# A change to a kernel

A Trainium2 kernel in raw Bass. Each change is traced through the code before it is run; then its result is given, and at the end why.

## The inputs

From the reference program:

~~~python
kernel_name = 'mk_metaformer_d1_conv_nchw384_r4_bbacc4'
~~~

The reference program's inputs, by name, type and shape:

~~~text
x: float32 [4, 96, 56, 56]
L0_conv_xl: float32 [1]
L0_conv_qkv_w: float32 [288, 96]
L0_conv_proj_w: float32 [96, 96]
L0_conv_proj_b: float32 [96]
L0_ffn_gate_w: float32 [96, 4]
L0_ffn_gate_b: float32 [4]
L0_ffn_w1: float32 [4, 96, 384]
L0_ffn_b1: float32 [4, 384]
L0_ffn_w2: float32 [4, 384, 96]
L0_ffn_b2: float32 [4, 96]
~~~

## The kernel

This version passes the check below. Parts that the changes do not touch are left out, as marked.

~~~python
from contextlib import ExitStack
import numpy as np
import concourse.bass as bass
from concourse import mybir
F32 = mybir.dt.float32
F16 = mybir.dt.float16
ALU = mybir.AluOpType
ACT = mybir.ActivationFunctionType
AX = mybir.AxisListType
B, C, H, W = 4, 96, 56, 56
SP = 8
G = H // SP
GP = G + 2
N = G * G
K9 = 3 * GP
PT = 2 * W
TU = SP * W // PT
UT = TU * PT
U = B * G
T = G * TU
IMG = H * W
TOK = B * IMG
HEADS = 8
HD = C // HEADS
E = 4
HID = 4 * C
CH = HID // 128
CB = C + 1
WS = 64.0
BANK = 512
ZONE = 32
NEG = -1.0e30
def constants():
    p = np.arange(128)
    cell = (p % W) // SP + 1
    col = np.arange(GP)
    near = np.where(np.abs(col[None] - cell[:, None]) <= 1, 0.0, NEG)
    mean = (col[None] == cell[:, None]) / float(SP * SP)
    e = np.arange(E)
    below = np.tile((e[None, :] < e[:, None]).reshape(1, E * E), (128, 1))
    rank = np.tile((e - 1.5)[None], (128, 1))
    table = np.concatenate([np.eye(128), np.tile(near, (1, 3)), mean, below, rank], axis=1)
    inner = np.zeros((GP, GP))
    inner[1:-1, 1:-1] = 1.0
    row = np.tile(np.concatenate([inner.reshape(-1), np.zeros(9)]), (1, B))
    return table.astype(np.float32), row.astype(np.float32)
AW = GP * GP + 9
def build(nc, x, xtok, table, inner, wqkv, wproj, bproj, gate_w, gate_b, w1, b1, w2, b2, gates, out):
    with ExitStack() as ctx:
        def sb(name, shape, dt=F32):
            return ctx.enter_context(nc.sbuf_tensor(name, shape, dt))
        def sem(name):
            return ctx.enter_context(nc.semaphore(name))
        tab = sb("tab", [128, table.shape[1]])
        o = 0
        ident = tab[:, 0:128]
        o = 128
        near = tab[:, o:o + K9]
        o += K9
        cellmean = tab[:, o:o + GP]
        o += GP
        below = tab[:, o:o + E * E]
        o += E * E
        rankmax = tab[:, o:o + E]
        ident16 = sb("ident16", [128, 128], F16)
        wqkv_sb = sb("wqkv_sb", [C, 3 * C])
        wproj_sb = sb("wproj_sb", [CB, C])
        gate_hl = sb("gate_hl", [CB, 2 * E], F16)
        w1_hi = sb("w1_hi", [CB, E * HID], F16)
        w1_lo = sb("w1_lo", [CB, E * HID], F16)
        w2_hi = sb("w2_hi", [128, E * CH, C], F16)
        w2_lo = sb("w2_lo", [128, E * CH, C], F16)
        b2_sb = sb("b2_sb", [C, E])
        gate_st = sb("gate_st", [CB, E])
        xt = sb("xt", [PT, 2, T, CB])
        xm = xt[:, 0, :, 0:C]
        x16 = xt[:, 1, :, :].rearrange("p t c -> p (t c)").bitcast(F16)[:, 0:2 * T * C].rearrange(
            "p (t h c) -> p t h c", h=2, c=C)
        st = sb("st", [PT, T, 6])
        mom = sb("mom", [PT, 5, T])
        rstd = sb("rstd", [PT, T])
        minus_half = sb("minus_half", [PT, 1])
        sf = sb("sf", [C, GP * GP])
        aff = sb("aff", [PT, T, K9])
        affs = sb("affs", [PT, 2, T])
        aff16 = sb("aff16", [PT, T, 3 * ZONE], F16)
        affT = sb("affT", [3 * ZONE, TOK], F16)
        sft = sb("sft", [CB, B * N])
        zeros = sb("zeros", [PT, CB])
        sftT = sb("sftT", [N, B, C])
        srec = sb("srec", [N, B])
# ... lines 92 to 95 left out
        vT = sb("vT", [N, B, C])
        xhl = sb("xhl", [CB, 2, TOK], F16)
        ao = sb("ao", [N, B, C])
        aoT = sb("aoT", [CB, B, AW])
        so = sb("so", [3 * ZONE, U, C], F16)
        asm = sb("asm", [N, 3, B * HEADS])
        gl = sb("gl", [PT, T, E])
        gs = sb("gs", [PT, 4, T])
        gc = sb("gc", [PT, T, E * E])
        ga = sb("ga", [PT, 2, T, E])
        gT = sb("gT", [T * E, PT])
        big = sb("big", [128, 8 * CH * UT], F16)
        w1_st = big[0:CB, 0:2 * E * HID].bitcast(F32)
        w2_st = big[:, 2 * E * HID:2 * E * HID + 2 * E * CH * C].bitcast(F32)
        prob = big[0:N, 0:2 * B * HEADS * N].bitcast(F32).rearrange("p (b h n) -> p b h n", b=B, h=HEADS)
        probT = big[0:N, 2 * B * HEADS * N:4 * B * HEADS * N].bitcast(F32).rearrange(
            "p (b h n) -> p b h n", b=B, h=HEADS)
        HW_ = CH * UT
        h32 = [big[:, 2 * i * HW_:2 * (i + 1) * HW_].bitcast(F32).rearrange("p (c n) -> p c n", c=CH)
               for i in range(2)]
        hh = [big[:, (4 + i) * HW_:(5 + i) * HW_].rearrange("p (c n) -> p c n", c=CH) for i in range(2)]
        hl = [big[:, (6 + i) * HW_:(7 + i) * HW_].rearrange("p (c n) -> p c n", c=CH) for i in range(2)]
        gb = [sb(f"gb{i}", [C, E, UT]) for i in range(3)]
        res = [sb(f"res{i}", [C, UT]) for i in range(3)]
        acc = [sb(f"acc{i}", [C, UT]) for i in range(2)]
        ps = ctx.enter_context(nc.psum_tensor("ps", [128, 8, BANK], F32))
        names = """consts_in xt_in0 xt_in1 xm_in0 xm_in1 init_done pool_init weights_ready split_step
            moments_ready rstd_ready xn_ready sf_done sf_ready xnC_done xnC_ready
            logits_done shifted exp_ready aff_ready aff_hi aff_lo sft_done sft_ready affT_done affT_ready
            attn_pe attn_dve attn_act attn_step so_hi so_lo norm1_step norm3_step
            side_done side_read x2_ready x2_hi x2_lo xhl_ready gate_shifted gate_exp gate_ready gT_copied gates_out
            z_done hh_ready h_ready hl_ready y_done y_read sum_done unit_in0 unit_in1 unit_in2
            out_stored0 out_stored1 out_stored2""".split()
        S = {n: sem(n) for n in names}
        N_CONST = 11
        block = ctx.enter_context(nc.Block())
        def rowcols(b, r):
            return bass.ds(b * IMG + r * UT, UT)
        SIDE, Y = 7, 6
        PIX, MEAN, SCALE, TURN, GATE, GT = 2, 9, 11, 13, 20, 26
        early = {PIX + r: ("pix", r) for r in range(G)} | {TURN + r: ("turn", r) for r in range(G)}
        early |= {GATE: ("gate", 0), GT: ("gT", 0)}
        SLOTS = G * E
        CUT = 4
        order = []
        for slot in range(SLOTS):
            if slot in early:
                order.append(early[slot])
            if slot % E == 0:
                order.append(("res", slot // E))
        alone = [v for v in order if v[0] != "res"]
        def visit(b, kind, r):
            if isinstance(b, int) and b == -1:
                return alone.index((kind, r))
            if isinstance(b, int) and b == B - 1:
                return len(alone) + (B - 1) * len(order) + r
            return b * len(order) + (len(alone) + order.index((kind, r)))
        def banks_of(b):
            n = BANK // C
            return (2 * b, range(0, n)), (2 * b + 1, range(n, G))
        def buf(r):
            return r % 2 if r < G - 1 else 2
        def uses(b, r):
            return b * 3 + (r // 2 + 1) if r < G - 1 else b + 1
        @block.sync
        def _(sp):
            def load_phase1(b):
                sp.dma_start(xt[:, b % 2, :, 0:C], xtok[:, b, :, :]).then_inc(S[f"xt_in{b % 2}"], 16)
            load_phase1(0)
            for dst, src in ((tab[:], table), (wqkv_sb[:], wqkv), (wproj_sb[0:C, :], wproj),
                             (wproj_sb[C:CB, :], bproj), (gate_st[0:C, :], gate_w), (gate_st[C:CB, :], gate_b)):
                sp.dma_start(dst, src).then_inc(S["consts_in"], 16)
            load_phase1(1)
            for dst, src in ((w1_st[0:C, :], w1), (w1_st[C:CB, :], b1), (w2_st, w2), (b2_sb[:], b2)):
                sp.dma_start(dst, src).then_inc(S["consts_in"], 16)
            sp.wait_ge(S["init_done"], 1)
            sp.dma_start(aoT[C:CB, :, :], inner.rearrange("o (b n) -> o b n", b=B)).then_inc(S["consts_in"], 16)
            for b in range(2, B):
                sp.wait_ge(S["sft_done"], b - 1)
                load_phase1(b)
            def load_unit(b, r, with_gates=True):
                k_ = buf(r)
                sp.dma_start(res[k_][:], x[:, rowcols(b, r)]).then_inc(S[f"unit_in{k_}"], 16)
                sp.dma_start(gb[k_][:], gates[:, rowcols(b, r)].unsqueeze(0).to_broadcast([C, E, UT])
                             ).then_inc(S[f"unit_in{k_}"], 16)
            def store_unit(b, r):
                k_ = buf(r)
                sp.wait_ge(S["sum_done"], b * SLOTS + ((r + 1) * E + 2))
                sp.dma_start(out[:, rowcols(b, r)], res[k_][:]).then_inc(S[f"out_stored{k_}"], 16)
                sp.wait_ge(S[f"out_stored{k_}"], uses(b, r) * 16)
            sp.wait_ge(S["gates_out"], 16)
            for r in (0, 1, G - 1):
                load_unit(0, r)
            with sp.Fori(0, B - 1) as b:
                for r in range(G):
                    store_unit(b, r)
                    if r < 4:
                        load_unit(b, r + 2)
                    else:
                        if r == 4:
                            sp.wait_ge(S["gates_out"], b * 16 + 32)
                        load_unit(b + 1, r - 4 if r < G - 1 else r)
            for r in range(G):
                store_unit(B - 1, r)
                if r < 4:
                    load_unit(B - 1, r + 2)
        @block.gpsimd
        def _(pool):
            for n, (what, value) in enumerate(((xt[:, :, :, C:CB], 1.0), (minus_half[:], -0.5),
                                               (xhl[C:CB, 0, :], 1.0), (xhl[C:CB, 1, :], 0.0))):
                pool.memset(what, value).then_inc(S["pool_init"], 1)
                pool.wait_ge(S["pool_init"], n + 1)
            def inverse_deviation(n):
                pool.wait_ge(S["moments_ready"], n + 1)
                pool.tensor_tensor(rstd[:], mom[:, 4, :], minus_half[:].to_broadcast([PT, T]),
                                   ALU.pow).then_inc(S["rstd_ready"], 1)
            with pool.Fori(0, B + 1) as n:
                inverse_deviation(n)
            def high_part(img, r):
                pool.wait_ge(S["x2_ready"], img * G + (r + 1))
                pool.tensor_tensor(x16[:, r * TU:(r + 1) * TU, 0, :], xm[:, r * TU:(r + 1) * TU, :],
                                   zeros[:, 0:C].unsqueeze(1).to_broadcast([PT, TU, C]), ALU.add
                                   ).then_inc(S["x2_hi"], 1)
                pool.wait_ge(S["x2_hi"], img * G + (r + 1))
            for r in range(G):
                high_part(0, r)
            def add_experts(b, last):
                for r in range(G):
                    for e in range(E):
                        if not last and r * E + e == MEAN:
                            inverse_deviation(b + (B + 1))
                        if not last and 0 <= r * E + e - SCALE - 1 < G:
                            high_part(b + 1, r * E + e - SCALE - 1)
                        n = b * SLOTS + (r * E + e)
                        pool.wait_ge(S["y_read"], n + 2)
                        pool.wait_ge(S["sum_done"], n + 2)
                        pool.tensor_tensor(res[buf(r)][:], res[buf(r)][:], acc[e % 2][:], ALU.add
                                           ).then_inc(S["sum_done"], 1)
            with pool.Fori(0, B - 1) as b:
                add_experts(b, False)
            add_experts(B - 1, True)
        @block.scalar
        def _(act):
            act.wait_ge(S["init_done"], 1)
            for b in range(B):
                for r in range(G):
                    act.wait_ge(S["xnC_done"], b * G + r + 1)
                    act.copy(xnC[:, r * UT:(r + 1) * UT], ps[0:C, 3 + r % 2, 0:UT]).then_inc(S["xnC_ready"], 1)
                act.wait_ge(S["shifted"], b + 1)
                act.activation(aff[:], aff[:], ACT.Exp, scale=float(C) ** -0.5).then_inc(S["exp_ready"], 1)
                act.wait_ge(S["aff_ready"], b + 1)
                for zone in (0, 2):
                    act.copy(aff16[:, :, zone * ZONE:zone * ZONE + K9], aff[:]).then_inc(S["aff_hi"], 1)
                for r in range(G):
                    act.wait_ge(S["affT_done"], b * G + r + 1)
                    act.copy(affT[:, rowcols(b, r)], ps[0:3 * ZONE, r % 2, 0:UT // 2].bitcast(F16)
                             ).then_inc(S["affT_ready"], 1)
            act.wait_ge(S["attn_pe"], 3)
            act.copy(k.rearrange("p (a h) n -> p a (h n)", h=2), ps[0:HD, 4:8, 0:2 * B * N]
                     ).then_inc(S["attn_act"], 1)
            act.wait_ge(S["attn_dve"], 5)
            act.activation(prob, prob, ACT.Exp, scale=float(HD) ** -0.5).then_inc(S["attn_act"], 1)
            for b in range(B):
                act.wait_ge(S["attn_pe"], 9 + b)
# ... lines 260 to 266 left out
            def side(b, slot, img):
                r = slot - TURN
                if 0 <= r < G:
                    n = visit(b, "turn", r)
                    act.wait_ge(S["side_done"], n + 1)
                    act.copy(xhl[0:C, :, rowcols(img, r)],
                             ps[0:C, SIDE, 0:UT].bitcast(F16).rearrange("p (h n) -> p h n", h=2)
                             ).then_inc(S["side_read"], 1)
                if slot == GATE + 1:
                    act.wait_ge(S["gate_shifted"], img + 1)
                    act.activation(gl[:], gl[:], ACT.Exp, scale=1.0 / WS).then_inc(S["gate_exp"], 1)
                if slot == GT:
                    n = visit(b, "gT", 0)
                    act.wait_ge(S["side_done"], n + 1)
                    act.copy(gT[:], ps[0:T * E, SIDE, 0:PT]).then_inc(S["side_read"], 1)
                    act.wait_ge(S["side_read"], n + 1)
                    act.dma_start(gates[:, bass.ds(img * IMG, IMG)].rearrange("e (t p) -> t e p", p=PT),
                                  gT[:]).then_inc(S["gates_out"], 16)
            def hidden(i, e):
                z = ps[:, CH * (e % 2):CH * (e % 2) + CH, 0:UT]
                act.wait_ge(S["z_done"], i + 1)
                act.wait_ge(S["y_done"], i)
                act.activation(hh[e % 2], z, ACT.Gelu, scale=1.0 / WS).then_inc(S["hh_ready"], 1)
                act.activation(h32[e % 2], z, ACT.Gelu, scale=1.0 / WS).then_inc(S["h_ready"], 1)
            def load_image(img):
                for part, (t0, t1) in enumerate(((0, CUT * TU), (CUT * TU, T))):
                    act.dma_start(xm[:, t0:t1, :], xtok[:, bass.ds(img, 1), t0:t1, :].rearrange(
                        "p o t c -> p (o t) c")).then_inc(S[f"xm_in{part}"], 16)
            act.wait_ge(S["sft_done"], B - 1)
            load_image(0)
            for slot in range(SLOTS):
                side(-1, slot, 0)
            act.wait_ge(S["z_done"], 1)
            act.activation(hh[0], ps[:, 0:CH, 0:UT], ACT.Gelu, scale=1.0 / WS).then_inc(S["hh_ready"], 1)
            act.activation(h32[0], ps[:, 0:CH, 0:UT], ACT.Gelu, scale=1.0 / WS).then_inc(S["h_ready"], 1)
            with act.Fori(0, B - 1) as b:
                act.wait_ge(S["x2_lo"], b * G + G)
# ... lines 304 to 310 left out
        def _(dve):
            class Steps:
                def __init__(self, name):
                    self.sem, self.base, self.n = S[name], 0, 0
                def image(self, b, per):
                    assert self.n in (0, per), self.n
                    self.base, self.n = b * per, 0
                def mark(self, ins):
                    ins.then_inc(self.sem, 1)
                    self.n += 1
                def settle(self):
                    dve.wait_ge(self.sem, self.base + self.n)
                def link(self, ins):
                    self.mark(ins)
                    self.settle()
            s = Steps("split_step")
            s.mark(dve.memset(sf[:], 0.0))
            s.mark(dve.memset(zeros[:], 0.0))
            s.mark(dve.memset(aff16[:], 0.0))
            s.mark(dve.memset(so[:], 0.0))
            for n, (name, start) in enumerate((("y_done", 1), ("y_read", 1), ("h_ready", 1), ("sum_done", 2))):
                dve.memset(asm[:, 0, n:n + 1], 0.0).then_inc(S[name], start)
            s.settle()
            dve.memset(aoT[:], 0.0).then_inc(S["init_done"], 1)
            dve.wait_ge(S["consts_in"], 16 * N_CONST)
            s.mark(dve.tensor_copy(ident16[:], ident))
            for hi, lo, src in ((gate_hl[:, 0:E], gate_hl[:, E:2 * E], gate_st[:]), (w1_hi[:], w1_lo[:], w1_st),
                                (w2_hi[:].rearrange("p a c -> p (a c)"), w2_lo[:].rearrange("p a c -> p (a c)"),
                                 w2_st)):
                s.link(dve.tensor_scalar(hi, src, WS, None, ALU.mult))
                s.mark(dve.scalar_tensor_tensor(out=lo, in0=src, scalar=WS, in1=hi, op0=ALU.mult,
                                                op1=ALU.subtract))
            s.settle()
            dve.tensor_scalar(b2_sb[:], b2_sb[:], WS, None, ALU.mult).then_inc(S["weights_ready"], 1)
            dve.wait_ge(S["weights_ready"], 1)
            dve.wait_ge(S["pool_init"], 4)
            def moments(s, eps):
                me, mo, qe, qo = (st[:, :, i] for i in (1, 4, 2, 5))
                s.mark(dve.tensor_tensor(mom[:, 1, :], me, mo, ALU.subtract))
                s.mark(dve.tensor_tensor(mom[:, 0, :], me, mo, ALU.add))
                s.link(dve.tensor_tensor(mom[:, 2, :], qe, qo, ALU.add))
                s.mark(dve.scalar_tensor_tensor(out=mom[:, 3, :], in0=mom[:, 1, :], scalar=0.25,
                                                in1=mom[:, 1, :], op0=ALU.mult, op1=ALU.mult))
                s.mark(dve.tensor_scalar(mom[:, 0, :], mom[:, 0, :], 0.5, None, ALU.mult))
                s.link(dve.tensor_scalar(mom[:, 2, :], mom[:, 2, :], 1.0 / C, eps, ALU.mult, ALU.add))
                dve.tensor_tensor(mom[:, 4, :], mom[:, 3, :], mom[:, 2, :], ALU.add).then_inc(
                    S["moments_ready"], 1)
            def per_token(v, t0, t1):
                return v[:, t0:t1].unsqueeze(2).to_broadcast([PT, t1 - t0, C])
            def centre(img, r0, r1):
                t0, t1 = r0 * TU, r1 * TU
                return dve.tensor_tensor(img[:, t0:t1, :], img[:, t0:t1, :], per_token(mom[:, 0, :], t0, t1),
                                         ALU.subtract)
            def scale(img, r, ready):
                t0, t1 = r * TU, (r + 1) * TU
                dve.tensor_tensor(img[:, t0:t1, :], img[:, t0:t1, :], per_token(rstd, t0, t1), ALU.mult
                                  ).then_inc(ready, 1)
            s = Steps("norm1_step")
            def image(b):
                return xt[:, b % 2, :, 0:C]
            def statistics(b):
                dve.wait_ge(S[f"xt_in{b % 2}"], 16 * (b // 2 + 1))
                for t in range(T):
                    ins = dve.bn_stats(st[:, t, :], image(b)[:, t, :])
                s.link(ins)
                moments(s, 1e-6)
                s.mark(centre(image(b), 0, G))
            def finish_norm(b):
                s.settle()
                dve.wait_ge(S["rstd_ready"], b + 1)
                for r in range(G):
                    scale(image(b), r, S["xn_ready"])
            statistics(0)
            finish_norm(0)
            for b in range(B):
                dve.wait_ge(S["sf_done"], b + 1)
                dve.tensor_copy(sf[:, GP:GP * (G + 1)], ps[0:C, 2, 0:G * GP]).then_inc(S["sf_ready"], 1)
                if b + 1 < B:
                    statistics(b + 1)
                dve.wait_ge(S["logits_done"], b + 1)
                cut = 4 * TU
                for bank, t0, t1 in ((5, 0, cut), (6, cut, T)):
                    s.mark(dve.tensor_tensor(
                        aff[:, t0:t1, :],
                        ps[0:PT, bank, 0:(t1 - t0) * K9].rearrange("p (t n) -> p t n", n=K9),
                        near[0:PT, :].unsqueeze(1).to_broadcast([PT, t1 - t0, K9]), ALU.add))
                s.settle()
                s.link(dve.tensor_reduce(affs[:, 0, :], aff[:], AX.X, ALU.max))
                dve.tensor_tensor(aff[:], aff[:], affs[:, 0, :].unsqueeze(2).to_broadcast([PT, T, K9]),
                                  ALU.subtract).then_inc(S["shifted"], 1)
                dve.wait_ge(S["exp_ready"], b + 1)
                s.link(dve.tensor_reduce(affs[:, 1, :], aff[:], AX.X, ALU.add))
                s.link(dve.reciprocal(affs[:, 1, :], affs[:, 1, :]))
                dve.tensor_tensor(aff[:], aff[:], affs[:, 1, :].unsqueeze(2).to_broadcast([PT, T, K9]),
                                  ALU.mult).then_inc(S["aff_ready"], 1)
                if b + 1 < B:
                    finish_norm(b + 1)
                dve.wait_ge(S["aff_hi"], b * 2 + 1)
                dve.tensor_tensor(aff16[:, :, ZONE:ZONE + K9], aff[:], aff16[:, :, 0:K9],
                                  ALU.subtract).then_inc(S["aff_lo"], 1)
                dve.wait_ge(S["sft_done"], b + 1)
                dve.tensor_copy(sft[:, bass.ds(b * N, N)].rearrange("p (i j) -> p i j", j=G),
                                ps[0:CB, 7, 0:GP * GP].rearrange("p (i j) -> p i j", j=GP)[:, 1:G + 1, 1:G + 1]
                                ).then_inc(S["sft_ready"], 1)
            s = Steps("attn_step")
            def grid(bank, rows, cols, n):
                return ps[0:rows, bank, 0:n * cols].rearrange("p (b c) -> p b c", b=n)
            dve.wait_ge(S["attn_pe"], 1)
            sT = grid(0, N, CB, B)
            s.link(dve.tensor_scalar(srec[:], sT[:, :, C], 1e-12, None, ALU.add))
            s.link(dve.reciprocal(srec[:], srec[:]))
            dve.tensor_tensor(sftT[:], sT[:, :, 0:C], srec[:].unsqueeze(2).to_broadcast([N, B, C]),
                              ALU.mult).then_inc(S["attn_dve"], 1)
            dve.wait_ge(S["attn_pe"], 2)
            dve.tensor_copy(sfn[:], grid(1, C, N, B)).then_inc(S["attn_dve"], 1)
# ... lines 426 to 432 left out
            def stat(i):
                return asm[:, i, :].rearrange("p (b h) -> p b h", b=B)
            s.link(dve.tensor_reduce(stat(0), sc, AX.X, ALU.max))
            dve.tensor_tensor(prob, sc, stat(0).unsqueeze(3).to_broadcast([N, B, HEADS, N]),
                              ALU.subtract).then_inc(S["attn_dve"], 1)
            dve.wait_ge(S["attn_act"], 2)
            s.link(dve.tensor_reduce(stat(1), prob, AX.X, ALU.add))
            s.link(dve.reciprocal(asm[:, 2, :], asm[:, 1, :]))
            dve.wait_ge(S["attn_pe"], 6)
            dve.tensor_copy(probT.rearrange("p b h n -> p b (h n)"), ps[0:N, 0:4, 0:HEADS * N]
                            ).then_inc(S["attn_dve"], 1)
            dve.wait_ge(S["attn_pe"], 7)
            dve.tensor_tensor(ao[:].rearrange("p b (h d) -> p (b h) d", h=HEADS),
                              ps[0:N, 4, 0:B * C].rearrange("p (g d) -> p g d", d=HD),
                              asm[:, 2, :].unsqueeze(2).to_broadcast([N, B * HEADS, HD]),
                              ALU.mult).then_inc(S["attn_dve"], 1)
            dve.wait_ge(S["attn_pe"], 8)
            for b in range(B):
# ... lines 451 to 463 left out
            PER = 24
            def side_first(b, slot, img):
                r = slot - PIX
                if 0 <= r < G:
                    if r == 0:
                        s.image(img, PER)
                    if r in (0, CUT):
                        dve.wait_ge(S[f"xm_in{r // CUT}"], img * 16 + 16)
                    dve.wait_ge(S["side_done"], visit(b, "pix", r) + 1)
                    rows = xm[:, r * TU:(r + 1) * TU, :]
                    dve.tensor_tensor(rows, rows, ps[0:PT, SIDE, 0:TU * C].rearrange("p (t c) -> p t c", c=C),
                                      ALU.add).then_inc(S["side_read"], 1)
            def side_last(b, slot, img):
# ... lines 477 to 483 left out
                if slot == MEAN:
                    moments(s, 1e-5)
                    dve.wait_ge(S["moments_ready"], img + (B + 1))
                for k_, (r0, r1) in enumerate(((0, 2), (2, 4), (4, G))):
                    if slot == MEAN + k_:
# ... lines 489 to 512 left out
            def over_experts(v):
                return v.unsqueeze(2).to_broadcast([PT, T, E])
            def gate_logits(b, img):
                n = visit(b, "gate", 0)
                dve.wait_ge(S["side_done"], n + 1)
                dve.tensor_reduce(gl[:], ps[0:PT, SIDE, 0:2 * T * E].rearrange("p (t h e) -> p t e h", h=2, e=E),
                                  AX.X, ALU.add).then_inc(S["side_read"], 1)
                dve.wait_ge(S["side_read"], n + 1)
                s.link(dve.tensor_reduce(gs[:, 0, :], gl[:], AX.X, ALU.max))
                dve.tensor_tensor(gl[:], gl[:], over_experts(gs[:, 0, :]), ALU.subtract
                                  ).then_inc(S["gate_shifted"], 1)
            pair = gc[:].rearrange("p t (e j) -> p t e j", e=E)
            def gate_probabilities(img):
                dve.wait_ge(S["gate_exp"], img + 1)
                s.link(dve.tensor_reduce(gs[:, 1, :], gl[:], AX.X, ALU.add))
                s.link(dve.reciprocal(gs[:, 1, :], gs[:, 1, :]))
                s.link(dve.tensor_tensor(gl[:], gl[:], over_experts(gs[:, 1, :]), ALU.mult))
            def gate_pairs():
                s.link(dve.tensor_tensor(pair, gl[:].unsqueeze(2).to_broadcast([PT, T, E, E]),
                                         gl[:].unsqueeze(3).to_broadcast([PT, T, E, E]), ALU.is_ge))
                s.link(dve.tensor_tensor(gc[:], gc[:], below[0:PT, :].unsqueeze(1).to_broadcast([PT, T, E * E]),
                                         ALU.mult))
            def gate_ranks():
                s.mark(dve.tensor_reduce(ga[:, 0, :, :], pair, AX.X, ALU.add))
                s.link(dve.tensor_reduce(ga[:, 1, :, :], gc[:].rearrange("p t (e j) -> p t j e", e=E), AX.X,
                                         ALU.add))
                s.link(dve.tensor_tensor(ga[:, 0, :, :], ga[:, 0, :, :], ga[:, 1, :, :], ALU.subtract))
            def gate_chosen():
                s.link(dve.tensor_tensor(ga[:, 0, :, :], ga[:, 0, :, :],
                                         rankmax[0:PT, :].unsqueeze(1).to_broadcast([PT, T, E]), ALU.is_lt))
                s.link(dve.tensor_tensor(gl[:], gl[:], ga[:, 0, :, :], ALU.mult))
            def gate_weights():
                s.link(dve.tensor_reduce(gs[:, 2, :], gl[:], AX.X, ALU.add))
                s.link(dve.tensor_scalar(gs[:, 2, :], gs[:, 2, :], WS, WS * 1e-9, ALU.mult, ALU.add))
                s.link(dve.reciprocal(gs[:, 2, :], gs[:, 2, :]))
                dve.tensor_tensor(gl[:], gl[:], over_experts(gs[:, 2, :]), ALU.mult
                                  ).then_inc(S["gate_ready"], 1)
            def low_part(i, e):
                dve.wait_ge(S["h_ready"], i + 2)
                dve.tensor_tensor(hl[e % 2], h32[e % 2], hh[e % 2], ALU.subtract).then_inc(S["hl_ready"], 1)
            def residual(b, r):
                dve.wait_ge(S[f"unit_in{buf(r)}"], uses(b, r) * 32)
                dve.wait_ge(S["side_done"], visit(b, "res", r) + 1)
                dve.tensor_tensor(res[buf(r)][:], res[buf(r)][:], ps[0:C, SIDE, 0:UT], ALU.add
                                  ).then_inc(S["side_read"], 1)
            def weigh(i, r, e):
                dve.wait_ge(S["y_done"], i + 2)
                dve.wait_ge(S["sum_done"], i + 1)
                dve.scalar_tensor_tensor(out=acc[e % 2][:], in0=ps[0:C, Y, 0:UT], scalar=b2_sb[:, e:e + 1],
                                         in1=gb[buf(r)][:, e, :], op0=ALU.add, op1=ALU.mult
                                         ).then_inc(S["y_read"], 1)
            def experts(b, last):
# ... lines 565 to 582 left out
            with dve.Fori(0, B - 1) as b:
                experts(b, False)
            s.image(0, PER)
            experts(B - 1, True)
        @block.tensor
        def _(pe):
            pe.wait_ge(S["consts_in"], 16 * N_CONST)
            pe.wait_ge(S["weights_ready"], 1)
            for b in range(B):
                for r in range(G):
                    pe.wait_ge(S["xn_ready"], b * G + r + 1)
                    for j in range(TU):
                        ins = pe.matmul(ps[0:C, 2, r * GP:(r + 1) * GP], xt[:, b % 2, r * TU + j, 0:C],
                                        cellmean[0:PT, :], start=(j == 0), stop=(j == TU - 1))
                    if r == G - 1:
                        ins.then_inc(S["sf_done"], 1)
                    if r >= 2:
                        pe.wait_ge(S["xnC_ready"], b * G + r - 1)
                    for j in range(TU):
                        ins = pe.transpose(ps[0:C, 3 + r % 2, j * PT:(j + 1) * PT],
                                           xt[:, b % 2, r * TU + j, 0:C], ident[0:PT, 0:PT])
                    ins.then_inc(S["xnC_done"], 1)
                pe.wait_ge(S["sf_ready"], b + 1)
                for r in range(G):
                    pe.wait_ge(S["xnC_ready"], b * G + r + 1)
                    for j in range(TU):
                        t = r % 4 * TU + j
                        c0 = r * UT + j * PT
                        ins = pe.matmul(ps[0:PT, 5 + r // 4, t * K9:(t + 1) * K9], xnC[:, c0:c0 + PT],
                                        sf[:, r * GP:r * GP + K9], start=True, stop=True)
                ins.then_inc(S["logits_done"], 1)
                pe.wait_ge(S["aff_ready"], b + 1)
                pe.matmul(ps[0:CB, 7, 0:GP * GP], zeros[:], ident[0:PT, 0:GP * GP], start=True, stop=False,
                          skip_group_check=True)
                for t in range(T):
                    r = t // TU
                    ins = pe.matmul(ps[0:CB, 7, r * GP:r * GP + K9], xt[:, b % 2, t, :], aff[:, t, :],
                                    start=False, stop=(t == T - 1), skip_group_check=True)
                ins.then_inc(S["sft_done"], 1)
                pe.wait_ge(S["aff_hi"], b * 2 + 2)
                pe.wait_ge(S["aff_lo"], b + 1)
                for r in range(G):
                    if r >= 2:
                        pe.wait_ge(S["affT_ready"], b * G + r - 1)
                    for j in range(TU):
                        ins = pe.transpose(ps[0:3 * ZONE, r % 2, j * PT // 2:(j + 1) * PT // 2].bitcast(F16),
                                           aff16[:, r * TU + j, :], ident16[0:PT, 0:PT])
                    ins.then_inc(S["affT_done"], 1)
                pe.wait_ge(S["sft_ready"], b + 1)
                pe.wait_ge(S["affT_ready"], b * G + G)
            for b in range(B):
                ins = pe.transpose(ps[0:N, 0, b * CB:(b + 1) * CB], sft[:, b * N:(b + 1) * N], ident[0:CB, 0:CB])
            ins.then_inc(S["attn_pe"], 1)
            pe.wait_ge(S["attn_dve"], 1)
            for b in range(B):
                ins = pe.transpose(ps[0:C, 1, b * N:(b + 1) * N], sftT[:, b, :], ident[0:N, 0:N])
            ins.then_inc(S["attn_pe"], 1)
            pe.wait_ge(S["attn_dve"], 2)
# ... lines 641 to 660 left out
            for b in range(B):
                for h in range(HEADS):
                    ins = pe.transpose(ps[0:N, b, h * N:(h + 1) * N], prob[:, b, h, :], ident[0:N, 0:N])
            ins.then_inc(S["attn_pe"], 1)
            pe.wait_ge(S["attn_dve"], 6)
# ... lines 666 to 682 left out
            def side(b, slot, img):
                if slot not in early:
                    return
                kind, r = early[slot]
                n = visit(b, kind, r)
                if not isinstance(n, int) or n > 0:
                    pe.wait_ge(S["side_read"], n)
                if kind == "pix":
                    for j in range(TU):
                        ins = pe.matmul(ps[0:PT, SIDE, j * C:(j + 1) * C],
                                        affT[:, bass.ds(img * IMG + (r * UT + j * PT), PT)],
                                        so[:, bass.ds(img * G + r, 1), :].rearrange("p o c -> p (o c)"),
                                        start=True, stop=True)
                elif kind == "turn":
                    pe.wait_ge(S["x2_hi"], img * G + (r + 1))
                    pe.wait_ge(S["x2_lo"], img * G + (r + 1))
                    for half in range(2):
                        for j in range(TU):
                            c0 = (half * UT + j * PT) // 2
                            ins = pe.transpose(ps[0:C, SIDE, c0:c0 + PT // 2].bitcast(F16),
                                               x16[:, r * TU + j, half, :], ident16[0:PT, 0:PT])
                elif kind == "gate":
                    for t in range(T):
                        for half in range(2):
                            ins = pe.matmul(ps[0:PT, SIDE, t * 2 * E:(t + 1) * 2 * E],
                                            xhl[:, half, bass.ds(img * IMG + t * PT, PT)], gate_hl[:],
                                            start=(half == 0), stop=(half == 1))
                else:
                    pe.wait_ge(S["gate_ready"], img + 1)
                    ins = pe.transpose(ps[0:T * E, SIDE, 0:PT], gl[:].rearrange("p t e -> p (t e)"),
                                       ident[0:PT, 0:PT])
                ins.then_inc(S["side_done"], 1)
            def residual(b, r):
                pe.wait_ge(S["side_read"], visit(b, "res", r))
                pe.matmul(ps[0:C, SIDE, 0:UT], so[:, bass.ds(b * G + r, 1), :].rearrange("p o c -> p (o c)"),
                          affT[:, rowcols(b, r)], start=True, stop=True).then_inc(S["side_done"], 1)
            def first_layer(b, r, e):
                for c in range(CH):
                    w0 = e * HID + c * 128
                    for n, (ww, half) in enumerate(((w1_hi, 0), (w1_hi, 1), (w1_lo, 0))):
                        ins = pe.matmul(ps[:, CH * (e % 2) + c, 0:UT], ww[:, w0:w0 + 128],
                                        xhl[:, half, rowcols(b, r)], start=(n == 0), stop=(n == 2))
                ins.then_inc(S["z_done"], 1)
            def second_layer(i, e):
                y = ps[0:C, Y, 0:UT]
                pe.wait_ge(S["y_read"], i + 1)
                pe.wait_ge(S["hh_ready"], i + 1)
                for c in range(CH):
                    pe.matmul(y, w2_hi[:, e * CH + c, :], hh[e % 2][:, c, :], start=(c == 0), stop=False)
                    pe.matmul(y, w2_lo[:, e * CH + c, :], hh[e % 2][:, c, :], start=False, stop=False)
                pe.wait_ge(S["hl_ready"], i + 1)
                for c in range(CH):
                    ins = pe.matmul(y, w2_hi[:, e * CH + c, :], hl[e % 2][:, c, :], start=False,
                                    stop=(c == CH - 1))
                ins.then_inc(S["y_done"], 1)
# ... lines 738 to 758 left out
def kernel(x, L0_conv_xl, L0_conv_qkv_w, L0_conv_proj_w, L0_conv_proj_b, L0_ffn_gate_w, L0_ffn_gate_b, L0_ffn_w1,
# ... lines 760 to 762 left out
    def lay(a):
        return np.ascontiguousarray(np.asarray(a))
# ... lines 765 to 782 left out
    args = [nc.dram_tensor(n, a.shape, mybir.dt.from_np(a.dtype), kind="ExternalInput").ap()
            for n, a in arrays.items()]
    gates = nc.dram_tensor("gates", [E, TOK], F32, kind="Internal").ap()
    out = nc.dram_tensor("out", [C, TOK], F32, kind="ExternalOutput").ap()
# ... lines 787 to 790 left out
~~~

## The check

Each version is built for the chip and then run in the instruction-level simulator with its race detector on. The run must end, and the outputs must be finite and agree with the reference within bounds. A version can fail by a data race, a semaphore race, a deadlock, NaN or inf, wrong values, a read of memory that it has not written, or a refusal by the build. The simulator fills memory that was never written with NaN and refuses most reads of bytes that still belong to an earlier tile.

## Change 1, to the kernel above

~~~diff
--- before.py
+++ after.py
@@ -73,8 +73,8 @@
         b2_sb = sb("b2_sb", [C, E])
         gate_st = sb("gate_st", [CB, E])
         xt = sb("xt", [PT, 2, T, CB])
-        xm = xt[:, 0, :, 0:C]
-        x16 = xt[:, 1, :, :].rearrange("p t c -> p (t c)").bitcast(F16)[:, 0:2 * T * C].rearrange(
+        xm = xt[:, 1, :, 0:C]
+        x16 = xt[:, 0, :, :].rearrange("p t c -> p (t c)").bitcast(F16)[:, 0:2 * T * C].rearrange(
             "p (t h c) -> p t h c", h=2, c=C)
         st = sb("st", [PT, T, 6])
         mom = sb("mom", [PT, 5, T])
@@ -104,12 +104,15 @@
         gc = sb("gc", [PT, T, E * E])
         ga = sb("ga", [PT, 2, T, E])
         gT = sb("gT", [T * E, PT])
-        big = sb("big", [128, 8 * CH * UT], F16)
+        STAGED = 2 * E * (HID + CH * C)
+        big = sb("big", [128, max(8 * CH * UT, STAGED + 2 * T * CB)], F16)
         w1_st = big[0:CB, 0:2 * E * HID].bitcast(F32)
         w2_st = big[:, 2 * E * HID:2 * E * HID + 2 * E * CH * C].bitcast(F32)
         prob = big[0:N, 0:2 * B * HEADS * N].bitcast(F32).rearrange("p (b h n) -> p b h n", b=B, h=HEADS)
         probT = big[0:N, 2 * B * HEADS * N:4 * B * HEADS * N].bitcast(F32).rearrange(
             "p (b h n) -> p b h n", b=B, h=HEADS)
+        images = [xt[:, 0, :, :], xt[:, 1, :, :],
+                  big[0:PT, STAGED:STAGED + 2 * T * CB].bitcast(F32).rearrange("p (t c) -> p t c", c=CB)]
         HW_ = CH * UT
         h32 = [big[:, 2 * i * HW_:2 * (i + 1) * HW_].bitcast(F32).rearrange("p (c n) -> p c n", c=CH)
                for i in range(2)]
@@ -119,7 +122,7 @@
         res = [sb(f"res{i}", [C, UT]) for i in range(3)]
         acc = [sb(f"acc{i}", [C, UT]) for i in range(2)]
         ps = ctx.enter_context(nc.psum_tensor("ps", [128, 8, BANK], F32))
-        names = """consts_in xt_in0 xt_in1 xm_in0 xm_in1 init_done pool_init weights_ready split_step
+        names = """consts_in xa_in0 xa_in1 xa_in2 xb_in0 xb_in1 xb_in2 xm_in0 xm_in1 init_done pool_init weights_ready weights_step zeros_step
             moments_ready rstd_ready xn_ready sf_done sf_ready xnC_done xnC_ready
             logits_done shifted exp_ready aff_ready aff_hi aff_lo sft_done sft_ready affT_done affT_ready
             attn_pe attn_dve attn_act attn_step so_hi so_lo norm1_step norm3_step
@@ -128,6 +131,10 @@
             out_stored0 out_stored1 out_stored2""".split()
         S = {n: sem(n) for n in names}
         N_CONST = 11
+        N_POOL = 5
+        CUT = 4
+        def image(b):
+            return images[b % 3]
         block = ctx.enter_context(nc.Block())
         def rowcols(b, r):
             return bass.ds(b * IMG + r * UT, UT)
@@ -136,7 +143,6 @@
         early = {PIX + r: ("pix", r) for r in range(G)} | {TURN + r: ("turn", r) for r in range(G)}
         early |= {GATE: ("gate", 0), GT: ("gT", 0)}
         SLOTS = G * E
-        CUT = 4
         order = []
         for slot in range(SLOTS):
             if slot in early:
@@ -160,7 +166,9 @@
         @block.sync
         def _(sp):
             def load_phase1(b):
-                sp.dma_start(xt[:, b % 2, :, 0:C], xtok[:, b, :, :]).then_inc(S[f"xt_in{b % 2}"], 16)
+                for part, t0, t1 in (("a", 0, CUT * TU), ("b", CUT * TU, T)):
+                    sp.dma_start(image(b)[:, t0:t1, 0:C], xtok[:, b, t0:t1, :]
+                                 ).then_inc(S[f"x{part}_in{b % 3}"], 16)
             load_phase1(0)
             for dst, src in ((tab[:], table), (wqkv_sb[:], wqkv), (wproj_sb[0:C, :], wproj),
                              (wproj_sb[C:CB, :], bproj), (gate_st[0:C, :], gate_w), (gate_st[C:CB, :], gate_b)):
@@ -170,8 +178,9 @@
                 sp.dma_start(dst, src).then_inc(S["consts_in"], 16)
             sp.wait_ge(S["init_done"], 1)
             sp.dma_start(aoT[C:CB, :, :], inner.rearrange("o (b n) -> o b n", b=B)).then_inc(S["consts_in"], 16)
-            for b in range(2, B):
-                sp.wait_ge(S["sft_done"], b - 1)
+            load_phase1(2)
+            for b in range(3, B):
+                sp.wait_ge(S["sft_done"], b - 2)
                 load_phase1(b)
             def load_unit(b, r, with_gates=True):
                 k_ = buf(r)
@@ -201,8 +210,9 @@
                     load_unit(B - 1, r + 2)
         @block.gpsimd
         def _(pool):
-            for n, (what, value) in enumerate(((xt[:, :, :, C:CB], 1.0), (minus_half[:], -0.5),
-                                               (xhl[C:CB, 0, :], 1.0), (xhl[C:CB, 1, :], 0.0))):
+            for n, (what, value) in enumerate(((minus_half[:], -0.5), (xt[:, :, :, C:CB], 1.0),
+                                               (images[2][:, :, C:CB], 1.0), (xhl[C:CB, 0, :], 1.0),
+                                               (xhl[C:CB, 1, :], 0.0))):
                 pool.memset(what, value).then_inc(S["pool_init"], 1)
                 pool.wait_ge(S["pool_init"], n + 1)
             def inverse_deviation(n):
@@ -237,12 +247,16 @@
         @block.scalar
         def _(act):
             act.wait_ge(S["init_done"], 1)
-            for b in range(B):
+            def channel_major(b):
                 for r in range(G):
                     act.wait_ge(S["xnC_done"], b * G + r + 1)
                     act.copy(xnC[:, r * UT:(r + 1) * UT], ps[0:C, 3 + r % 2, 0:UT]).then_inc(S["xnC_ready"], 1)
+            channel_major(0)
+            for b in range(B):
                 act.wait_ge(S["shifted"], b + 1)
                 act.activation(aff[:], aff[:], ACT.Exp, scale=float(C) ** -0.5).then_inc(S["exp_ready"], 1)
+                if b + 1 < B:
+                    channel_major(b + 1)
                 act.wait_ge(S["aff_ready"], b + 1)
                 for zone in (0, 2):
                     act.copy(aff16[:, :, zone * ZONE:zone * ZONE + K9], aff[:]).then_inc(S["aff_hi"], 1)
@@ -292,7 +306,7 @@
                 for part, (t0, t1) in enumerate(((0, CUT * TU), (CUT * TU, T))):
                     act.dma_start(xm[:, t0:t1, :], xtok[:, bass.ds(img, 1), t0:t1, :].rearrange(
                         "p o t c -> p (o t) c")).then_inc(S[f"xm_in{part}"], 16)
-            act.wait_ge(S["sft_done"], B - 1)
+            act.wait_ge(S["sft_done"], 2)
             load_image(0)
             for slot in range(SLOTS):
                 side(-1, slot, 0)
@@ -323,7 +337,7 @@
                 def link(self, ins):
                     self.mark(ins)
                     self.settle()
-            s = Steps("split_step")
+            s = Steps("zeros_step")
             s.mark(dve.memset(sf[:], 0.0))
             s.mark(dve.memset(zeros[:], 0.0))
             s.mark(dve.memset(aff16[:], 0.0))
@@ -332,18 +346,6 @@
                 dve.memset(asm[:, 0, n:n + 1], 0.0).then_inc(S[name], start)
             s.settle()
             dve.memset(aoT[:], 0.0).then_inc(S["init_done"], 1)
-            dve.wait_ge(S["consts_in"], 16 * N_CONST)
-            s.mark(dve.tensor_copy(ident16[:], ident))
-            for hi, lo, src in ((gate_hl[:, 0:E], gate_hl[:, E:2 * E], gate_st[:]), (w1_hi[:], w1_lo[:], w1_st),
-                                (w2_hi[:].rearrange("p a c -> p (a c)"), w2_lo[:].rearrange("p a c -> p (a c)"),
-                                 w2_st)):
-                s.link(dve.tensor_scalar(hi, src, WS, None, ALU.mult))
-                s.mark(dve.scalar_tensor_tensor(out=lo, in0=src, scalar=WS, in1=hi, op0=ALU.mult,
-                                                op1=ALU.subtract))
-            s.settle()
-            dve.tensor_scalar(b2_sb[:], b2_sb[:], WS, None, ALU.mult).then_inc(S["weights_ready"], 1)
-            dve.wait_ge(S["weights_ready"], 1)
-            dve.wait_ge(S["pool_init"], 4)
             def moments(s, eps):
                 me, mo, qe, qo = (st[:, :, i] for i in (1, 4, 2, 5))
                 s.mark(dve.tensor_tensor(mom[:, 1, :], me, mo, ALU.subtract))
@@ -365,29 +367,48 @@
                 t0, t1 = r * TU, (r + 1) * TU
                 dve.tensor_tensor(img[:, t0:t1, :], img[:, t0:t1, :], per_token(rstd, t0, t1), ALU.mult
                                   ).then_inc(ready, 1)
+            def split_weights():
+                s = Steps("weights_step")
+                dve.wait_ge(S["consts_in"], 16 * N_CONST)
+                s.mark(dve.tensor_copy(ident16[:], ident))
+                for hi, lo, src in ((gate_hl[:, 0:E], gate_hl[:, E:2 * E], gate_st[:]),
+                                    (w1_hi[:], w1_lo[:], w1_st),
+                                    (w2_hi[:].rearrange("p a c -> p (a c)"),
+                                     w2_lo[:].rearrange("p a c -> p (a c)"), w2_st)):
+                    s.link(dve.tensor_scalar(hi, src, WS, None, ALU.mult))
+                    s.mark(dve.scalar_tensor_tensor(out=lo, in0=src, scalar=WS, in1=hi, op0=ALU.mult,
+                                                    op1=ALU.subtract))
+                s.settle()
+                dve.tensor_scalar(b2_sb[:], b2_sb[:], WS, None, ALU.mult).then_inc(S["weights_ready"], 1)
+                dve.wait_ge(S["weights_ready"], 1)
             s = Steps("norm1_step")
-            def image(b):
-                return xt[:, b % 2, :, 0:C]
             def statistics(b):
-                dve.wait_ge(S[f"xt_in{b % 2}"], 16 * (b // 2 + 1))
-                for t in range(T):
-                    ins = dve.bn_stats(st[:, t, :], image(b)[:, t, :])
+                for part, t0, t1 in (("a", 0, CUT * TU), ("b", CUT * TU, T)):
+                    dve.wait_ge(S[f"x{part}_in{b % 3}"], 16 * (b // 3 + 1))
+                    for t in range(t0, t1):
+                        ins = dve.bn_stats(st[:, t, :], image(b)[:, t, 0:C])
                 s.link(ins)
                 moments(s, 1e-6)
-                s.mark(centre(image(b), 0, G))
+                dve.wait_ge(S["moments_ready"], b + 1)
+                s.mark(centre(image(b)[:, :, 0:C], 0, G))
             def finish_norm(b):
                 s.settle()
                 dve.wait_ge(S["rstd_ready"], b + 1)
                 for r in range(G):
-                    scale(image(b), r, S["xn_ready"])
+                    scale(image(b)[:, :, 0:C], r, S["xn_ready"])
+            def grid_ready(b):
+                dve.wait_ge(S["sf_done"], b + 1)
+                dve.tensor_copy(sf[:, GP:GP * (G + 1)], ps[0:C, 2, 0:G * GP]).then_inc(S["sf_ready"], 1)
             statistics(0)
             finish_norm(0)
-            for b in range(B):
-                dve.wait_ge(S["sf_done"], b + 1)
-                dve.tensor_copy(sf[:, GP:GP * (G + 1)], ps[0:C, 2, 0:G * GP]).then_inc(S["sf_ready"], 1)
+            split_weights()
+            grid_ready(0)
+            for b in range(B):
                 if b + 1 < B:
                     statistics(b + 1)
                 dve.wait_ge(S["logits_done"], b + 1)
+                if b > 0:
+                    dve.wait_ge(S["aff_hi"], 2 * b)
                 cut = 4 * TU
                 for bank, t0, t1 in ((5, 0, cut), (6, cut, T)):
                     s.mark(dve.tensor_tensor(
@@ -398,13 +419,16 @@
                 s.link(dve.tensor_reduce(affs[:, 0, :], aff[:], AX.X, ALU.max))
                 dve.tensor_tensor(aff[:], aff[:], affs[:, 0, :].unsqueeze(2).to_broadcast([PT, T, K9]),
                                   ALU.subtract).then_inc(S["shifted"], 1)
+                if b + 1 < B:
+                    finish_norm(b + 1)
                 dve.wait_ge(S["exp_ready"], b + 1)
                 s.link(dve.tensor_reduce(affs[:, 1, :], aff[:], AX.X, ALU.add))
                 s.link(dve.reciprocal(affs[:, 1, :], affs[:, 1, :]))
                 dve.tensor_tensor(aff[:], aff[:], affs[:, 1, :].unsqueeze(2).to_broadcast([PT, T, K9]),
                                   ALU.mult).then_inc(S["aff_ready"], 1)
                 if b + 1 < B:
-                    finish_norm(b + 1)
+                    grid_ready(b + 1)
+                dve.wait_ge(S["aff_ready"], b + 1)
                 dve.wait_ge(S["aff_hi"], b * 2 + 1)
                 dve.tensor_tensor(aff16[:, :, ZONE:ZONE + K9], aff[:], aff16[:, :, 0:K9],
                                   ALU.subtract).then_inc(S["aff_lo"], 1)
@@ -587,21 +611,21 @@
         @block.tensor
         def _(pe):
             pe.wait_ge(S["consts_in"], 16 * N_CONST)
-            pe.wait_ge(S["weights_ready"], 1)
-            for b in range(B):
+            def cells_and_channels(b):
                 for r in range(G):
                     pe.wait_ge(S["xn_ready"], b * G + r + 1)
                     for j in range(TU):
-                        ins = pe.matmul(ps[0:C, 2, r * GP:(r + 1) * GP], xt[:, b % 2, r * TU + j, 0:C],
+                        ins = pe.matmul(ps[0:C, 2, r * GP:(r + 1) * GP], image(b)[:, r * TU + j, 0:C],
                                         cellmean[0:PT, :], start=(j == 0), stop=(j == TU - 1))
                     if r == G - 1:
                         ins.then_inc(S["sf_done"], 1)
-                    if r >= 2:
+                    if b * G + r >= 2:
                         pe.wait_ge(S["xnC_ready"], b * G + r - 1)
                     for j in range(TU):
                         ins = pe.transpose(ps[0:C, 3 + r % 2, j * PT:(j + 1) * PT],
-                                           xt[:, b % 2, r * TU + j, 0:C], ident[0:PT, 0:PT])
+                                           image(b)[:, r * TU + j, 0:C], ident[0:PT, 0:PT])
                     ins.then_inc(S["xnC_done"], 1)
+            def logits(b):
                 pe.wait_ge(S["sf_ready"], b + 1)
                 for r in range(G):
                     pe.wait_ge(S["xnC_ready"], b * G + r + 1)
@@ -611,25 +635,37 @@
                         ins = pe.matmul(ps[0:PT, 5 + r // 4, t * K9:(t + 1) * K9], xnC[:, c0:c0 + PT],
                                         sf[:, r * GP:r * GP + K9], start=True, stop=True)
                 ins.then_inc(S["logits_done"], 1)
+            cells_and_channels(0)
+            logits(0)
+            for b in range(B):
+                if b + 1 < B:
+                    cells_and_channels(b + 1)
                 pe.wait_ge(S["aff_ready"], b + 1)
+                pe.wait_ge(S["pool_init"], N_POOL)
+                if b > 0:
+                    pe.wait_ge(S["sft_ready"], b)
                 pe.matmul(ps[0:CB, 7, 0:GP * GP], zeros[:], ident[0:PT, 0:GP * GP], start=True, stop=False,
                           skip_group_check=True)
                 for t in range(T):
                     r = t // TU
-                    ins = pe.matmul(ps[0:CB, 7, r * GP:r * GP + K9], xt[:, b % 2, t, :], aff[:, t, :],
+                    ins = pe.matmul(ps[0:CB, 7, r * GP:r * GP + K9], image(b)[:, t, :], aff[:, t, :],
                                     start=False, stop=(t == T - 1), skip_group_check=True)
                 ins.then_inc(S["sft_done"], 1)
+                if b + 1 < B:
+                    logits(b + 1)
                 pe.wait_ge(S["aff_hi"], b * 2 + 2)
                 pe.wait_ge(S["aff_lo"], b + 1)
+                if b == 0:
+                    pe.wait_ge(S["weights_ready"], 1)
                 for r in range(G):
-                    if r >= 2:
+                    if b * G + r >= 2:
                         pe.wait_ge(S["affT_ready"], b * G + r - 1)
                     for j in range(TU):
                         ins = pe.transpose(ps[0:3 * ZONE, r % 2, j * PT // 2:(j + 1) * PT // 2].bitcast(F16),
                                            aff16[:, r * TU + j, :], ident16[0:PT, 0:PT])
                     ins.then_inc(S["affT_done"], 1)
-                pe.wait_ge(S["sft_ready"], b + 1)
-                pe.wait_ge(S["affT_ready"], b * G + G)
+            pe.wait_ge(S["sft_ready"], B)
+            pe.wait_ge(S["affT_ready"], B * G)
             for b in range(B):
                 ins = pe.transpose(ps[0:N, 0, b * CB:(b + 1) * CB], sft[:, b * N:(b + 1) * N], ident[0:CB, 0:CB])
             ins.then_inc(S["attn_pe"], 1)
~~~

### Trace

1. Hunks in order.
 - `xm` moves to `xt[:, 1]`, `x16` to `xt[:, 0]`.
 - `big` grows to `max(8*CH*UT, STAGED + 2*T*CB)`; `images` has three buffers, the third inside `big`.
 - Semaphores `xa_in0..2`, `xb_in0..2`, `weights_step`, `zeros_step` replace `xt_in*`, `split_step`; `N_POOL = 5`; `CUT` and `image` move up.
 - Sync: two-part loads; image 2 loads after `init_done`, image 3 after `sft_done >= 1`.
 - Pool: five memsets.
 - Scalar: `channel_major(b + 1)` after exp of b; `load_image(0)` waits `sft_done >= 2`.
 - Vector: weight split after the first norm, `pool_init` wait dropped, `finish_norm` and `grid_ready` of b+1 inside iteration b.
 - Tensor: `cells_and_channels`, `logits`, changed waits on banks 0, 1, 3, 4, 7, end-of-image waits taken out of the loop.

2. Sizes. G=7, GP=9, TU=4, PT=112, UT=448, T=28, CB=97, CH=3, N=49. `8*CH*UT` = 10752. STAGED = 8*(384+288) = 5376, exactly where `w2_st` ends (3072+2304). The third image takes 2*28*97 = 5432, so `big` is 10808 elements, 112 bytes a partition more. The fp32 view has 2716 = 28*97 elements at byte 10752, a multiple of four. The growth is small and the full total cannot be formed because lines 92 to 95 are left out.

3. Does image 2 overlap live data in `big`? Its range is 5376..10808. Staged weights end at 5376. `prob` covers 0..3136 and `probT` 3136..6272, which overlaps. `probT` is written by Vector after `attn_pe >= 6`, and `attn_pe` starts only after Tensor finished every image's `sft` matmuls in order. The hidden buffers come later still. Closed.

4. Image buffers. b=0 and 3 use `xt[:,0]`, 1 uses `xt[:,1]`, 2 uses `big`. Load 3 waits `sft_done >= 1`, counted on image 0's last matmul. All Tensor reads of image 0 (cells, transposes, sft) precede it, and the Trainium skill states that matmuls complete in program order. Semaphore values: `xa_in0` is awaited at 16, then 16*(3//3+1) = 32, and the second DMA is issued only after the first wait was met, so increments cannot mix. Each part has its own semaphore.

5. `xm` at `xt[:,1]` is reloaded after `sft_done >= 2`; image 1 is the only phase-1 user and is finished. `x16` covers `xt[:,0]` including the ones column. It is written after `x2_ready`, past the attention phase, so image 3's reads and the Pool memset are behind it.

6. Which waits went with the dropped `pool_init` on Vector? The ones columns are read by Tensor in the sft matmul, now behind `pe.wait_ge(S["pool_init"], N_POOL)`; the memsets number five. `minus_half` is read by Pool after its own wait. The `xhl` rows are read by Tensor after the same wait. Vector and DMA touch columns 0:C only in phase 1. Closed.

7. Which reads went with the dropped early `weights_ready` on Tensor? `ident16` is first read in the affT transposes, behind the `b == 0` wait. `zeros` and `sf` are set before `zeros_step` settles at 4, ahead of any `xn_ready`. The table and `wqkv` lie behind `consts_in >= 176` (6+4+1 DMAs). The weight split waits for the same count before reading the staged weights and has its own counter, local `s`, so `norm1_step` counts stay whole.

8. Banks 3 and 4. For b=1, r=0 the global index is 7 and the wait is `xnC_ready >= 6`, yet bank 3 was last used by index 6, needing 7. Does Tensor overwrite it? `logits(0)` comes before `cells_and_channels(1)` and waited for `xnC_ready >= 7`. r=1 uses bank 4, index 5, wait 7. r=2 waits 8, covering index 7. The pattern repeats for the later images.

9. Banks 0 and 1. For b=1, r=0 the wait is `affT_ready >= 6`, but bank 0 was last filled by index 6 and needs 7; the old end-of-loop wait is gone. Is there a collision with Scalar's read? Before that transpose Tensor waits `aff_hi >= 4`. Those increments sit on Scalar's copies of iteration 1, after the seventh `affT` copy of iteration 0 in Scalar's program. The Trainium skill calls ScalarE strict FIFO, and between them Scalar also waits for `shifted`, runs exp, seven channel copies and the `aff_ready` wait. So the read is done. r=1 waits 7 against a need of 6. The end waits for all 28 stand before the attention transposes. Closed.

10. Banks 2, 5, 6, 7. Bank 2 is rewritten by cells(b+1) after `logits(b)` waited `sf_ready >= b+1`. Banks 5 and 6 are rewritten by `logits(b+1)` after Tensor waited `aff_ready >= b+1`, which follows Vector's add. Bank 7 is rewritten after `sft_ready >= b`.

11. SBUF reuse. `sf` for b+1 is copied after `logits_done >= b+1`. `xnC` for b+1 is written by Scalar after `shifted >= b+1`, itself behind `logits_done`. `aff` for b+1 is written after `logits_done >= b+2`, which on Tensor follows sft(b), and after `aff_hi >= 2(b+1)`, which covers both Scalar copies. `aff16` zone writes of b+1 on Scalar follow `affT_done` for all of b; Vector's low write waits the new `aff_hi`, so the transposes of b are over too. `rstd` and `mom`: each finish_norm waits `rstd_ready` before the next statistics. The low part's read of `aff` has the added `aff_ready` wait.

12. Deadlock, b=0. Vector: statistics(1), `logits_done` 1, `shifted`, finish_norm(1) gives `xn_ready` up to 14. Scalar: exp, then channel copies 7..13 as Tensor transposes them. Vector raises `aff_ready` before waiting `sf_done` 2, which Tensor gives in cells(1) with Scalar draining banks 3 and 4. Tensor does sft(0), then `logits(1)` needs `sf_ready` 2, raised by Vector before it waits `aff_hi` and `sft_done`. Then `aff_hi` 2, `aff_lo` 1, affT. At b=2, statistics(3) needs load 3, gated by `sft_done` 1, long met. At b=3 no next image is touched and every wait is of already issued work. No cycle.

13. Left-out lines (experts, kernel, side_last and others) are unchanged; they are not judged here. No printed remaining line uses `split_step` or `xt_in`.

14. Weighing: no fault stands. The riskiest access is the affT transpose into bank 0 at the image change, one short on its own wait, closed by `pe.wait_ge(S["aff_hi"], b * 2 + 2)` and Scalar's order. The forecast is a pass.

Verdict before the run: it passes the check (chance of passing: 86 in 100).

### Result

The version failed with a data race.

~~~text
RaceCondition: Single-core race (core 0)
WRITE(aff) without proper synchronization with prior op READ(aff) which is DVE instruction #219, but this WRITE is only synchronized with DVE instructions through #218.
Prior Instruction I-1414 : DVE TensorTensor wait:S[aff_hi]>=5 out=[dt.float16@aff16_set+32:[[2688, 112], [96, 28], [1, 27]]] in=[dt.float32@aff_set:[[756, 112], [1, 756]], dt.float16@aff16_set:[[2688, 112], [96, 28], [1, 27]]] op=AluOpType.subtract  update:S[aff_lo]++1
Current Instruction I-1419 : DVE TensorTensor wait:S[aff_hi]>=6 out=[dt.float32@aff_set:[[756, 112], [1, 432]]] in=[dt.float32@ps_set+2560:[[4096, 112], [1, 432]], dt.float32@tab_set+128:[[184, 112], [0, 16], [1, 27]]] op=AluOpType.add  update:S[norm1_step]++1
~~~

## Trying a fix

Both instructions of the message are on Vector. I-1414, behind `aff_hi` at 5 = 2*2 + 1, is image 2's low-part subtract, which reads `aff`; I-1419, behind `aff_hi` at 6 = 2*3, is image 3's add of `near`, which overwrites it. The subtract is #219, and nothing Vector has waited for goes past #218. Before the change Tensor waited for `aff_lo` before the next logits, so `logits_done` vouched for the subtract. The change issues `logits(b + 1)` ahead of that wait. For images 1 and 2 the settled steps of `statistics(b + 1)` lie between and cover it; at b = 3 none runs. The new `aff_hi` wait covers Scalar's reads only. The repair must supply completion of the previous subtract. A wait for `aff_lo` >= b beside it does that and keeps Tensor's new order. The other printed reuses of `affs`, `mom` and `rstd` have settled steps between.

~~~diff
--- before.py
+++ after.py
@@ -410,4 +410,5 @@
                 if b > 0:
                     dve.wait_ge(S["aff_hi"], 2 * b)
+                    dve.wait_ge(S["aff_lo"], b)
                 cut = 4 * TU
                 for bank, t0, t1 in ((5, 0, cut), (6, cut, T)):
~~~

Before the add of image b exactly b subtracts have been issued, so `aff_lo` reaches b without help from later work; each needs only `aff_hi` at an earlier count, and no cycle arises. At b = 3 the wait for 3 covers #219. No memory or semaphore is added, and later increments come after the wait on the same engine. The remaining risk is a second race at an image change or in the left-out phases, hidden because the run stopped here. Chance of passing: 88 in 100.

The patched version passed the check.

The run confirms that `dve.wait_ge(S["aff_lo"], b)` cures the race and shows no second fault; the patched version was not run on a chip. The wait gives up no overlap with another engine's work that the code shows; at b=1 and b=2 it repeats order that is already there. The forecast's "each needs only `aff_hi` at an earlier count" is false: each subtract also waits for `aff_ready`, which Vector's own earlier multiply raises.

## Why change 1 failed

The rule, from the message, is that Vector program order alone does not order a write after an earlier read.

On a chip, harm is unlikely (not run): the Trainium skill makes VectorE strict FIFO, and the `sft` copy lies between the two. Its measured same-engine hazard is read-after-write; it does not settle this write-after-read.

The trace in hindsight. Step 11 went wrong. It says `aff` is rewritten "after `aff_hi >= 2(b+1)`, which covers both Scalar copies", and counts Tensor's sft and Scalar as the readers. It omits Vector's own low part as a reader of `aff`, so it names no wait that orders the new write after that read.

Step 11 even mentions the low part, but only for the waits in front of it, on `aff_hi` and `aff_ready`, not for what must wait for it. Listing every reader of `aff` and following `aff_lo` would have shown that its only printed waiter was Tensor. The many `s.link` calls also showed that this code settles Vector against Vector.

Step 14 therefore wrongly concluded that no fault stands, and ranked bank 0 as the riskiest access. The counts in steps 8, 9 and 12 recount correctly, and the run of the patched version showed no second fault.

To carry over. When work is moved ahead of a wait so that its completion signal comes sooner, list every reader of the buffer that the signal used to protect, same-engine Vector readers included, and check the last trip, where conditional work that settled them is missing.
